# A change to a kernel

A Trainium2 kernel in raw Bass. Each change is traced through the code before it is run; then its result is given, and at the end why.

## The inputs

From the reference program:

~~~python
kernel_name = 'mk_seq_postln_d1_jaxref_r4_63a783'
_drawn_inputs = setup_inputs
def setup_inputs(seed: int=0):
    np.random.seed(seed)
    _w = jnp.asarray
    def _L0_attn_setup():
        import jax, jax.numpy as jnp
        import numpy as np
        import math
        D_MODEL = 256
        NHEAD = 16
        FACTOR = 5
        key = jax.random.key(seed)
        ks = jax.random.split(key, 9)
        d = D_MODEL
        s = 1.0 / math.sqrt(d)
        x = jax.random.normal(ks[0], (2, 512, d), dtype=jnp.float32)
        Wq = jax.random.normal(ks[1], (d, d), dtype=jnp.float32) * s
        bq = jnp.zeros((d,), dtype=jnp.float32)
        Wk = jax.random.normal(ks[2], (d, d), dtype=jnp.float32) * s
        bk = jnp.zeros((d,), dtype=jnp.float32)
        Wv = jax.random.normal(ks[3], (d, d), dtype=jnp.float32) * s
        bv = jnp.zeros((d,), dtype=jnp.float32)
        Wo = jax.random.normal(ks[4], (d, d), dtype=jnp.float32) * s
        bo = jnp.zeros((d,), dtype=jnp.float32)
        return {'x': x, 'Wq': Wq, 'bq': bq, 'Wk': Wk, 'bk': bk, 'Wv': Wv, 'bv': bv, 'Wo': Wo, 'bo': bo}
    _L0_attn_in = _L0_attn_setup()
    def _L0_ffn_setup():
        import jax, jax.numpy as jnp
        import numpy as np
        DIM = 256
        HIDDEN = 768
        SCALE = 1.0 / 127.0
        def _dequant(w_int, dtype):
            return w_int.astype(dtype) * jnp.asarray(SCALE, dtype)
        key = jax.random.key(seed)
        k_x, k_g, k_u, k_d = jax.random.split(key, 4)
        x = jax.random.normal(k_x, (4, 512, DIM), dtype=jnp.float32)
        w_gate = jax.random.randint(k_g, (HIDDEN, DIM), -127, 128, dtype=jnp.int32)
        w_up = jax.random.randint(k_u, (HIDDEN, DIM), -127, 128, dtype=jnp.int32)
        w_down = jax.random.randint(k_d, (DIM, HIDDEN), -127, 128, dtype=jnp.int32)
        return {'x': x, 'w_gate': w_gate, 'w_up': w_up, 'w_down': w_down}
    _L0_ffn_in = _L0_ffn_setup()
    _d = {'L0_attn_x': _L0_attn_in['x'], 'L0_attn_Wq': _L0_attn_in['Wq'], 'L0_attn_bq': _L0_attn_in['bq'], 'L0_attn_Wk': _L0_attn_in['Wk'], 'L0_attn_bk': _L0_attn_in['bk'], 'L0_attn_Wv': _L0_attn_in['Wv'], 'L0_attn_bv': _L0_attn_in['bv'], 'L0_attn_Wo': _L0_attn_in['Wo'], 'L0_attn_bo': _L0_attn_in['bo'], 'L0_ffn_w_gate': _L0_ffn_in['w_gate'], 'L0_ffn_w_up': _L0_ffn_in['w_up'], 'L0_ffn_w_down': _L0_ffn_in['w_down']}
    _x0 = _d['L0_attn_x']
    _d['L0_attn_x'] = jax.random.normal(jax.random.fold_in(jax.random.key(seed), 1), (16, 512, 256), dtype=_x0.dtype)
    del _x0
    return _d
def setup_inputs(seed=0):
    import zlib
    import numpy as np
    out = dict(_drawn_inputs(seed))
    spreads = {'L0_attn_bq': (0.0, 0.1),
     'L0_attn_bk': (0.0, 0.1),
     'L0_attn_bv': (0.0, 0.1),
     'L0_attn_bo': (0.0, 0.1)}
    factors = {}
    for name, (base, spread) in spreads.items():
        noise = np.random.default_rng([zlib.crc32(name.encode()), seed]).standard_normal(out[name].shape)
        drawn = base * np.exp(spread * noise) if base else spread * noise
        out[name] = jnp.asarray(drawn.astype(out[name].dtype))
    for name, factor in factors.items():
        out[name] = (out[name] * factor).astype(out[name].dtype)
    return out
~~~

## The kernel

This version passes the check below. Parts that the changes do not touch are left out, as marked.

~~~python
from contextlib import ExitStack
import numpy as np
import concourse.bass as bass
from concourse import mybir
B, L, DM = 16, 512, 256
H, D = 16, 16
HID = 768
TOP = 31
P = 128
C = DM // P
NT = L // P
HG = P // 32
NG = H // HG
NF = HID // P
VW = 32
PAIRS = H * NT // 2
GP = PAIRS // NG
TILES = 2 * PAIRS
SCALE = float(D) ** -0.5
DEQ = float(np.float32(1.0 / 127.0))
EPS = 1e-5
GONE = -3.0e38
Z = 1.8
ABS_TO_SD = float(np.sqrt(np.pi / 2))
NB = 8
BW = L // NB
# ... lines 27 to 42 stand in the diff
ALU = mybir.AluOpType
ACT = mybir.ActivationFunctionType
def pair_place(j):
    grp, r = divmod(j, GP)
    return grp, r // 2, 2 * (r % 2)
def due(lag, k, first, rest):
    return (k >= lag and not rest) or (k < lag and not first)
def build(nc, xT, x, wqT, wkT, wvT, woT, bq, bk, bv, bo, wgT, wuT, wdT, ident_in, ranks_in, out):
    with ExitStack() as ctx:
        def sb(name, shape, dt=F32):
            return ctx.enter_context(nc.sbuf_tensor(name, shape, dt))
        def ps(name, shape):
            return ctx.enter_context(nc.psum_tensor(name, shape, F32))
        def sem(name):
            return ctx.enter_context(nc.semaphore(name))
        ident = sb("ident", [P, P])
        ones = sb("ones", [1, P])
        wqk = [sb(f"w{n}", [P, C, NG, HG, 32]) for n in "qk"]
        bqk = [sb(f"b{n}", [P, NG]) for n in "qk"]
# ... lines 62 to 65 left out
        wint = sb("wint", [P, 3, C * HID], I32)
# ... lines 67 to 70 left out
        xTs = sb("xTs", [P, C, L])
        xs = sb("xs", [P, NT, DM])
        QKT = [sb(f"{n}T", [P, NG, L]) for n in "QK"]
        V = sb("V", [P, NT, H, VW])
        ctxs = sb("ctxs", [P, NT, H, D])
        ctxr = sb("ctxr", [P, L])
        rden = sb("rden", [P, NT, HG])
        ctxT = sb("ctxT", [P, C, L])
# ... lines 79 to 81 left out
        veps = sb("veps", [P, NT])
        rstd = sb("rstd", [P, NT])
        x1 = sb("x1", [P, NT, DM])
        x1T = sb("x1T", [P, C, L])
        th = sb("th", [P, L])
        hgs = sb("hgs", [P, L])
        hT = sb("hT", [P, NF, L])
# ... lines 89 to 116 stand in the diff
        PT = sb("PT", [P, 2, 2, L])
        S_ps = [ps(f"S_ps{a}", [P, L]) for a in range(2)]
        PT_ps = [ps(f"PT_ps{a}", [P, L]) for a in range(2)]
        ctxT_ps = ps("ctxT_ps", [P, L])
        side_ps = [ps(f"side_ps{a}", [P, L]) for a in range(2)]
        work_ps = ps("work_ps", [P, L])
        w_loaded = sem("w_loaded")
        ffn_loaded = sem("ffn_loaded")
        xT_loaded = sem("xT_loaded")
        x_loaded = sem("x_loaded")
# ... lines 127 to 133 stand in the diff
        s_copied = sem("s_copied")
        max_done = sem("max_done")
# ... lines 136 to 145 stand in the diff
        thr_done = sem("thr_done")
        nmax_done = sem("nmax_done")
        exp_done = sem("exp_done")
        keep_done = sem("keep_done")
        p_done = sem("p_done")
        pT_done = sem("pT_done")
        pT_copied = sem("pT_copied")
# ... lines 153 to 156 left out
        ctx_taken = sem("ctx_taken")
# ... lines 158 to 176 left out
        def wait_apart(eng, s, value):
            eng.wait_ge(s, value)
            eng.nop(nofuse=True)
        @block.sync
        def _(sp):
            def load_xT(b):
                sp.dma_start(xTs[:, :, :], xT[b].rearrange("(c p) t -> p c t", p=P)).then_inc(xT_loaded, 16)
# ... lines 184 to 188 left out
            sp.dma_start(counts[:, :], ranks_in).then_inc(w_loaded, 16)
            sp.wait_ge(pads_zero, 4)
            for w, src in ((0, wqT), (1, wkT)):
                for c in range(C):
                    sp.dma_start(wqk[w][:, c, :, :, 0:D],
                                 src[c * P:(c + 1) * P, :].rearrange("p (g s d) -> p g s d", g=NG, s=HG)
# ... lines 195 to 202 left out
            def steps(b, last):
# ... lines 204 to 211 left out
            with sp.Fori(1, B - 1) as b:
                steps(b, False)
            steps(B - 1, True)
# ... lines 215 to 217 left out
            sp.wait_ge(xT_loaded, 16 * (B + 1))
        @block.scalar
        def _(act):
# ... lines 221 to 225 left out
                              w.rearrange("(c p) n -> p c n", p=P)).then_inc(ffn_loaded, 16)
            def project_copy(G, grp, what):
                act.wait_ge(proj_done, 3 * G + what + 1)
                if what < 2:
                    nc.scalar.activation(QKT[what][:, grp, :], work_ps[:, :], ACT.Identity,
                                         bias=bqk[what][:, grp:grp + 1]).then_inc(proj_copied, 1)
                else:
# ... lines 233 to 275 stand in the diff
                            if not (first and k < TURN + 2):
                                act.wait_ge(pv_done, b * PAIRS + k - TURN - 1)
# ... lines 278 to 286 stand in the diff
                        for i in range(2):
                            act.wait_ge(ctxT_done, b * 2 - 1 + i)
                            nc.scalar.activation(ctxT[:, :, i * 2 * P:(i + 1) * 2 * P]
                                                 .rearrange("p c (n t) -> p n c t", n=2),
                                                 side_ps[i][:, :].rearrange("p (n c t) -> p n c t", n=2, c=C),
                                                 ACT.Copy).then_inc(ctxT_copied, 1)
                    if k == X1_T:
                        for i in range(2):
                            act.wait_ge(x1T_done, b * 2 - 1 + i)
                            nc.scalar.activation(x1T[:, :, i * 2 * P:(i + 1) * 2 * P]
                                                 .rearrange("p c (n t) -> p n c t", n=2),
                                                 side_ps[i][:, :].rearrange("p (n c t) -> p n c t", n=2, c=C),
                                                 ACT.Copy).then_inc(x1T_copied, 1)
                    if k in FFN_SLOTS:
                        act.wait_ge(gate_done, (b - 1) * NF + FFN_SLOTS[k] + 1)
# ... lines 302 to 308 stand in the diff
            with act.Fori(1, B) as b:
                slots(b, False, False)
            slots(B, False, True)
        @block.tensor
        def _(pe):
            def project_products(grp, what):
                if what < 2:
                    for c in range(C):
                        mm = nc.tensor.matmul(work_ps[:, :], wqk[what][:, c, grp, :, :].rearrange("p s d -> p (s d)"),
                                              xTs[:, c, :], start=(c == 0), stop=(c == C - 1))
                else:
                    n = HG * D
                    for t in range(NT):
                        o = work_ps[:, t * n:(t + 1) * n]
                        for c in range(C):
                            nc.tensor.matmul(o, xTs[:, c, t * P:(t + 1) * P], wv[:, c, grp * n:(grp + 1) * n],
                                             start=(c == 0), stop=False)
                        mm = nc.tensor.matmul(o, ones[:, :], bvr[:, grp * n:(grp + 1) * n], start=False, stop=True)
                mm.then_inc(proj_done, 1)
            def scores(T, G, k, first):
                grp, strip, q0 = pair_place(k)
                if k % GP == 0:
# ... lines 331 to 361 stand in the diff
                tr.then_inc(pT_done, 1)
            def values(T0, G, j, first_group):
                grp, strip, q0 = pair_place(j)
                if j % GP == 0:
                    pe.wait_ge(proj_copied, 3 * G + 3)
                    if not first_group:
                        pe.wait_ge(raw_copied, G)
                pe.wait_ge(pT_copied, T0 + 2)
                for n in range(NT):
                    mm = nc.tensor.matmul(ctxT_ps[32 * strip:32 * strip + VW, q0 * P:(q0 + 2) * P],
# ... lines 372 to 380 stand in the diff
            def slots(b, first, rest):
                for k in range(PAIRS):
                    T = b * TILES + 2 * k
# ... lines 384 to 414 stand in the diff
                if k == CTX_T:
                    pe.wait_ge(ctx_taken, b * NG)
                    for i in range(2):
                        for n in range(2):
                            for c in range(C):
                                tr = nc.tensor.transpose(
                                    side_ps[i][:, (n * C + c) * P:(n * C + c + 1) * P],
# ... lines 422 to 424 left out
                if k == OUT_PROJ:
                    for i in range(2):
                        pe.wait_ge(ctxT_copied, b * 2 - 1 + i)
                        for n in range(2):
# ... lines 429 to 433 left out
                            mm = nc.tensor.matmul(o, ones[:, :], bor[:, :], start=False, stop=True)
                        mm.then_inc(oproj_done, 1)
                if k == X1_T:
# ... lines 437 to 443 left out
                if k in FFN_SLOTS:
# ... lines 445 to 449 left out
                    for i, w in enumerate((wg, wu)):
                        for c in range(C):
                            mm = nc.tensor.matmul(side_ps[i][:, :], w[:, c, f * P:(f + 1) * P], x1T[:, c, :],
                                                  start=(c == 0), stop=(c == C - 1))
                    mm.then_inc(gate_done, 1)
                if k == DOWN:
                    pe.wait_ge(h_done, b * NF)
                    for i in range(2):
                        for n in range(2):
                            t = 2 * i + n
                            for f in range(NF):
                                mm = nc.tensor.matmul(side_ps[i][:, n * DM:(n + 1) * DM],
                                                      hT[:, f, t * P:(t + 1) * P], wd[:, f, :],
                                                      start=(f == 0), stop=(f == NF - 1))
                        mm.then_inc(down_done, 1)
# ... lines 465 to 472 stand in the diff
                    project_products(G, what)
            slots(0, True, False)
            pe.wait_ge(ffn_loaded, 16 * 5)
            pe.wait_ge(deq_done, 3)
            with pe.Fori(1, B) as b:
                slots(b, False, False)
            slots(B, False, True)
        @block.vector
        def _(dve):
            steps = [0]
            def mark(ins):
                ins.then_inc(dve_step, 1)
                steps[0] += 1
# ... lines 486 to 550 stand in the diff
                n = 0
                for r in range(4):
                    src = S[:, j % 8, a, :] if r == 0 else W[:, :]
                    if r:
                        dve.wait_ge(general_step, n)
                    nc.vector.max(gtop[:, 8 * r:8 * r + 8], src).then_inc(general_step, 1)
                    n += 1
                    dve.wait_ge(general_step, n)
                    if r < 3:
# ... lines 560 to 576 stand in the diff
                nc.vector.reciprocal(rden[:, :, :], turned[:, :, :, D]).then_inc(rden_done, 1)
                dve.wait_ge(rden_done, G)
                nc.vector.tensor_tensor(ctxs[:, :, grp * HG:(grp + 1) * HG, :], turned[:, :, :, 0:D],
                                        rden[:, :, :].unsqueeze(3).to_broadcast([P, NT, HG, D]),
                                        ALU.mult).then_inc(ctx_taken, 1)
            def residual(b, i, ready, base):
                src = base[:, :, :]
                for h in range(2):
                    dve.wait_ge(ready, b * 2 - 1 + h)
                    nc.vector.tensor_tensor(res[:, 2 * h:2 * h + 2, :],
                                            side_ps[h][:, :].rearrange("p (n d) -> p n d", n=2),
                                            src[:, 2 * h:2 * h + 2, :], ALU.add).then_inc(res_done, 1)
                n0 = (b - 1) * 4 + 2 * i
                for t in range(NT):
                    dve.wait_ge(res_done, n0 + 1 + t // 2)
                    nc.vector.bn_stats(stats[:, t, :], res[:, t, :]).then_inc(stats_done, 1)
                for t in range(NT):
                    wait_apart(dve, stats_done, (b - 1) * 2 * NT + i * NT + t + 1)
                    nc.vector.bn_aggr(mv[:, t, :], stats[:, t, :]).then_inc(mv_done, 1)
            def slots(b, first, rest):
                if not first:
# ... lines 598 to 618 stand in the diff
                        continue
                    if k == OUT_PROJ:
                        dve.wait_ge(x_loaded, b * 16)
                        residual(b, 0, oproj_done, xs)
                    if k - 1 in FFN_SLOTS:
                        n = (b - 1) * NF + FFN_SLOTS[k - 1] + 1
                        dve.wait_ge(th_done, n)
                        nc.vector.scalar_tensor_tensor(out=hgs[:, :], in0=th[:, :], scalar=1.0, in1=side_ps[0][:, :],
                                                       op0=ALU.add, op1=ALU.mult).then_inc(hg_done, 1)
                        dve.wait_ge(hg_done, n)
                        nc.vector.scalar_tensor_tensor(out=hT[:, FFN_SLOTS[k - 1], :], in0=hgs[:, :], scalar=0.5,
                                                       in1=side_ps[1][:, :], op0=ALU.mult,
                                                       op1=ALU.mult).then_inc(h_done, 1)
                    if k == DOWN:
# ... lines 633 to 635 left out
            nc.vector.memset(onesc[:, :], 1.0)
            nc.vector.memset(ones[:, :], 1.0).then_inc(consts_done, 1)
            nc.vector.memset(V[:, :, :, D:VW], 0.0).then_inc(consts_done, 1)
            dve.wait_ge(consts_done, 2)
            nc.vector.memset(V[:, :, :, D:D + 1], 1.0).then_inc(consts_done, 1)
            slots(0, True, False)
            with dve.Fori(1, B) as b:
                slots(b, False, False)
# ... lines 644 to 656 stand in the diff
                    if not (first and k < PROB + 2):
                        pool.wait_ge(pT_done, T0 + a - 3)
                    nc.gpsimd.tensor_tensor(Pm[:, j % 2, a, :], E[:, j % 4, a, :], keep[:, a, :],
                                            ALU.mult).then_inc(p_done, 1)
            def layer_norm(b, i, dst, done):
                n = (b - 1) * 2 + i
                wait_apart(pool, mv_done, (n + 1) * NT)
                nc.gpsimd.tensor_scalar(veps[:, :], mv[:, :, 1], EPS, None, ALU.add).then_inc(ln_step, 1)
                pool.wait_ge(ln_step, 2 * n + 1)
                nc.gpsimd.tensor_tensor(rstd[:, :], veps[:, :], minus_half[:, :], ALU.pow).then_inc(ln_step, 1)
                wait_apart(pool, ln_step, 2 * n + 2)
                for t in range(NT):
                    nc.gpsimd.tensor_scalar(dst[:, t, :], res[:, t, :], mv[:, t, 0:1], rstd[:, t:t + 1],
                                            ALU.subtract, ALU.mult).then_inc(done, 1)
# ... lines 671 to 682 stand in the diff
                        layer_norm(b, 0, x1, x1_done)
                    if k == DOWN + 1:
# ... lines 685 to 694 stand in the diff
                nc.gpsimd.tensor_scalar(w[:, :, :].rearrange("p a n -> p (a n)"), wint[:, i, :], DEQ, None,
                                        ALU.mult).then_inc(deq_done, 1)
            slots(0, True, False)
            with pool.Fori(1, B) as b:
                slots(b, False, False)
            slots(B, False, True)
_INS = ["xT", "x", "wqT", "wkT", "wvT", "woT", "bq", "bk", "bv", "bo", "wgT", "wuT", "wdT", "ident", "ranks"]
def kernel(L0_attn_x, L0_attn_Wq, L0_attn_bq, L0_attn_Wk, L0_attn_bk, L0_attn_Wv, L0_attn_bv, L0_attn_Wo,
           L0_attn_bo, L0_ffn_w_gate, L0_ffn_w_up, L0_ffn_w_down):
    import concourse.bacc as _bacc
    from concourse.bass_utils import run_bass_kernel_spmd as _run
    laid_out = {
        "xT": L0_attn_x.transpose(0, 2, 1), "x": L0_attn_x,
        "wqT": L0_attn_Wq.T, "wkT": L0_attn_Wk.T, "wvT": L0_attn_Wv.T, "woT": L0_attn_Wo.T,
        "bq": L0_attn_bq.reshape(NG, HG, D).transpose(1, 2, 0), "bk": L0_attn_bk.reshape(NG, HG, D).transpose(1, 2, 0),
# ... lines 710 to 716 stand in the diff
    for name in _INS:
        a = np.ascontiguousarray(laid_out[name])
        arrays[f"in_{name}"] = a
        args.append(nc.dram_tensor(f"in_{name}", a.shape, mybir.dt.from_np(a.dtype), kind="ExternalInput").ap())
    out = nc.dram_tensor("out", (B, L, DM), F32, kind="ExternalOutput").ap()
    build(nc, *args, out)
    r = _run(nc, [arrays], core_ids=[0])
    return r.results[0]["out"]
~~~

## The check

Each version is built for the chip and then run in the instruction-level simulator with its race detector on. The run must end, and the outputs must be finite and agree with the reference within bounds. A version can fail by a data race, a semaphore race, a deadlock, NaN or inf, wrong values, a read of memory that it has not written, or a refusal by the build. The simulator fills memory that was never written with NaN and refuses most reads of bytes that still belong to an earlier tile.

## Change 1, to the kernel above

~~~diff
--- before.py
+++ after.py
@@ -27,16 +27,18 @@
 NC = NB * 8
 RANKS = 24
 LEAST = TOP - RANKS
-REMOVE = -1.0e30
-FINISH = 1
-CHECK = 2
-PROB = 3
-TURN = 4
-PV = 5
-CTX_T, OUT_PROJ, X1_T, FFN0, DOWN = 6, 7, 9, 10, 22
+TINY = 1.0e-30
+SPLIT = 1
+FINISH = 2
+CHECK = 3
+PROB = 4
+TURN = 5
+PV = 6
+CTX_T, OUT_PROJ, X1_T, FFN0, DOWN = 7, 8, 10, 11, 23
 FFN_SLOTS = {FFN0 + 2 * f: f for f in range(NF)}
 CTX_SLOT = PV
-PROJ_SLOTS = {6: (0,), 7: (1, 2)}
+PROJ_SLOTS = {1: 0, 3: 1, 5: 2}
+AHEAD = 2
 F32 = mybir.dt.float32
 I32 = mybir.dt.int32
 BF16 = mybir.dt.bfloat16
@@ -89,28 +91,27 @@
         outs = sb("outs", [P, NT, DM])
         S = sb("S", [P, 8, 2, L])
         W = sb("W", [P, L])
-        above = sb("above", [P, 2, L], BF16)
-        remove = sb("remove", [P, P], BF16)
-        junk = sb("junk", [P, 2, L], BF16)
+        Y = sb("Y", [P, 2, L])
+        junk = sb("junk", [P, 4, L], BF16)
         ssum = sb("ssum", [P, 2, 2])
         sabs = sb("sabs", [P, 2, 2])
-        cnt = sb("cnt", [P, 2, 2])
+        cnt = sb("cnt", [P, 4, 2])
         mean = sb("mean", [P, 2])
-        guess = sb("guess", [P, 2])
-        top = sb("top", [P, 4, 2, 8])
+        guess = sb("guess", [P, 2, 2])
+        top = sb("top", [P, 8, 2, 8])
         cand = sb("cand", [P, 2, 2, NB, 8])
         left = sb("left", [P, 2, NC])
         best = sb("best", [P, 2, RANKS])
         hit = sb("hit", [P, 2, RANKS])
         counts = sb("counts", [P, RANKS])
         hidden = sb("hidden", [P, 2])
-        flag = sb("flag", [P, 2, 3, 2])
-        flag_i = sb("flag_i", [1, 4], I32)
+        flag = sb("flag", [P, 2, 2])
+        flag_i = sb("flag_i", [1, 2, 4], I32)
         onesc = sb("onesc", [P, 1])
-        thr = sb("thr", [P, 4, 2])
+        thr = sb("thr", [P, 8, 2])
         gtop = sb("gtop", [P, 32])
         limit = sb("limit", [P, 8, 2])
-        nmax = sb("nmax", [P, 4, 2])
+        nmax = sb("nmax", [P, 8, 2])
         E = sb("E", [P, 4, 2, L])
         keep = sb("keep", [P, 2, L])
         Pm = sb("Pm", [P, 2, 2, L])
@@ -127,7 +128,6 @@
         pads_zero = sem("pads_zero")
         consts_done = sem("consts_done")
         deq_done = sem("deq_done")
-        remove_set = sem("remove_set")
         proj_done = sem("proj_done")
         proj_copied = sem("proj_copied")
         scores_done = sem("scores_done")
@@ -136,10 +136,8 @@
         dve_step = sem("dve_step")
         general_step = sem("general_step")
         abs_done = sem("abs_done")
-        mask_done = sem("mask_done")
-        y_done = sem("y_done")
+        guess_done = sem("guess_done")
         cnt_done = sem("cnt_done")
-        y_used = sem("y_used")
         flag_done = sem("flag_done")
         flag_summed = sem("flag_summed")
         flag_copied = sem("flag_copied")
@@ -233,43 +231,60 @@
                     nc.scalar.activation(V[:, :, grp * HG:(grp + 1) * HG, 0:D],
                                          work_ps[:, 0:NT * HG * D].rearrange("p (n h d) -> p n h d", n=NT, h=HG),
                                          ACT.Copy).then_inc(proj_copied, 1)
-            def scores_and_sums(T, k, first):
+            def copy_scores(T, n, k, first):
                 for a in range(2):
                     act.wait_ge(scores_done, T + a + 1)
                     if not (first and k < 8):
                         act.wait_ge(p_done, T + a - 15)
+                    if not (first and k < 2):
+                        act.wait_ge(guess_done, n - 1)
                     nc.scalar.activation(S[:, k % 8, a, :], S_ps[a][:, :], ACT.Copy,
                                          accum_out=ssum[:, k % 2, a:a + 1]).then_inc(s_copied, 1)
+            def sum_abs(T, k, first):
+                for a in range(2):
+                    act.wait_ge(s_copied, T + a + 1)
                     if not (first and k < 1):
-                        act.wait_ge(cnt_done, T + a - 1)
-                    nc.scalar.activation(junk[:, a, :], S_ps[a][:, :], ACT.Abs,
+                        act.wait_ge(abs_done, T + a - 1)
+                    nc.scalar.activation(junk[:, a, :], S[:, k % 8, a, :], ACT.Abs,
                                          accum_out=sabs[:, k % 2, a:a + 1]).then_inc(abs_done, 1)
-            def count_above(T, k):
-                for a in range(2):
-                    act.wait_ge(mask_done, T + a + 1)
-                    act.wait_ge(abs_done, T + a + 1)
-                    nc.scalar.activation(junk[:, a, :], above[:, a, :], ACT.Copy,
-                                         accum_out=cnt[:, k % 2, a:a + 1]).then_inc(cnt_done, 1)
+            def count_below(T0, n, j, first, k):
+                for a in range(2):
+                    act.wait_ge(guess_done, n + 1)
+                    if not (first and k < SPLIT + 1):
+                        act.wait_ge(cnt_done, T0 + a - 1)
+                    if not (first and k < SPLIT + 4):
+                        act.wait_ge(flag_done, n - 3)
+                    nc.scalar.activation(junk[:, 2 + a, :], S[:, j % 8, a, :], ACT.Sign,
+                                         bias=guess[:, j % 2, a:a + 1], scale=-1.0,
+                                         accum_out=cnt[:, j % 4, a:a + 1]).then_inc(cnt_done, 1)
+            def exponentials(T0, n, j, first, k):
+                for a in range(2):
+                    act.wait_ge(nmax_done, n + 1)
+                    if not (first and k < SPLIT + 4):
+                        act.wait_ge(p_done, T0 + a - 7)
+                    nc.scalar.activation(E[:, j % 4, a, :], S[:, j % 8, a, :], ACT.Exp,
+                                         bias=nmax[:, j % 8, a:a + 1], scale=SCALE).then_inc(exp_done, 1)
             def slots(b, first, rest):
                 for k in range(PAIRS):
                     T = b * TILES + 2 * k
+                    n = b * PAIRS + k
                     if k % GP == CTX_SLOT and not (first and k < GP) and not (rest and k >= GP):
                         act.wait_ge(pv_done, b * PAIRS + k - CTX_SLOT)
                         nc.scalar.activation(ctxr[:, :], ctxT_ps[:, :], ACT.Copy).then_inc(raw_copied, 1)
                     if not rest:
-                        scores_and_sums(T, k, first)
+                        copy_scores(T, n, k, first)
                     if due(CHECK, k, first, rest):
-                        act.wait_ge(flag_summed, b * PAIRS + k - CHECK + 1)
-                        nc.scalar.activation(flag_i[0:1, 2 * (k % 2):2 * (k % 2) + 2], PT_ps[0][0:1, 0:2],
+                        act.wait_ge(flag_summed, n - CHECK + 1)
+                        if not (first and k < CHECK + 2):
+                            act.wait_ge(thr_done, n - CHECK - 1)
+                        nc.scalar.activation(flag_i[0:1, (k - CHECK) % 2, 0:3], work_ps[0:1, 0:3],
                                              ACT.Copy).then_inc(flag_copied, 1)
+                    if due(SPLIT, k, first, rest):
+                        count_below(T - 2, n - 1, (k - 1) % PAIRS, first, k)
                     if not rest:
-                        count_above(T, k)
-                        for a in range(2):
-                            act.wait_ge(nmax_done, b * PAIRS + k + 1)
-                            if not (first and k < 4):
-                                act.wait_ge(p_done, T + a - 7)
-                            nc.scalar.activation(E[:, k % 4, a, :], S[:, k % 8, a, :], ACT.Exp,
-                                                 bias=nmax[:, k % 4, a:a + 1], scale=SCALE).then_inc(exp_done, 1)
+                        sum_abs(T, k, first)
+                    if due(SPLIT, k, first, rest):
+                        exponentials(T - 2, n - 1, (k - 1) % PAIRS, first, k)
                     if due(TURN, k, first, rest):
                         for a in range(2):
                             act.wait_ge(pT_done, T - 2 * TURN + a + 1)
@@ -278,9 +293,8 @@
                             nc.scalar.activation(PT[:, (k - TURN) % 2, a, :], PT_ps[a][:, :],
                                                  ACT.Copy).then_inc(pT_copied, 1)
                     if not rest and k % GP in PROJ_SLOTS:
-                        m = k // GP
-                        for what in PROJ_SLOTS[k % GP]:
-                            project_copy(b * NG + m + 3, (m + 3) % NG, what)
+                        m = k // GP + AHEAD
+                        project_copy(b * NG + m, m % NG, PROJ_SLOTS[k % GP])
                     if first:
                         continue
                     if k == CTX_T:
@@ -302,7 +316,7 @@
                         nc.scalar.activation(th[:, :], side_ps[0][:, :], ACT.Tanh, scale=0.5).then_inc(th_done, 1)
             act.wait_ge(consts_done, 3)
             act.wait_ge(w_loaded, 16 * N_W + 16)
-            for G in range(3):
+            for G in range(AHEAD):
                 for what in range(3):
                     project_copy(G, G, what)
             slots(0, True, False)
@@ -331,31 +345,29 @@
                     pe.wait_ge(proj_copied, 3 * G + 2)
                 for a in range(2):
                     if not (first and k == 0):
-                        pe.wait_ge(y_used, T + a - 1)
+                        pe.wait_ge(s_copied, T + a - 1)
                     lo = 32 * strip
                     q = (q0 + a) * P
                     nc.tensor.matmul(S_ps[a][:, :], QKT[0][lo:lo + D, grp, q:q + P], QKT[1][lo:lo + D, grp, :],
                                      start=True, stop=True, tile_position=(lo, 0)).then_inc(scores_done, 1)
-            def remove_above(T):
-                for a in range(2):
-                    pe.wait_ge(mask_done, T + a + 1)
-                    pe.wait_ge(abs_done, T + a + 1)
-                    nc.tensor.matmul(S_ps[a][:, :], remove[:, :], above[:, a, :], start=False, stop=True,
-                                     skip_group_check=True).then_inc(y_done, 1)
-            def sum_flags(n, k, first):
-                pe.wait_ge(flag_done, n + 1)
-                if not (first and k < 5):
-                    pe.wait_ge(pT_copied, 2 * n - 4)
-                for i in range(3):
-                    mm = nc.tensor.matmul(PT_ps[0][0:1, 0:2], onesc[:, :], flag[:, k % 2, i, :],
-                                          start=(i == 0), stop=(i == 2))
+            def sum_flags(b, k, first, rest):
+                pe.wait_ge(flag_done, b * PAIRS + k - CHECK + 1)
+                m, r = divmod(k, GP)
+                projected = 0 if rest else 3 * m + sum(r > slot for slot in PROJ_SLOTS)
+                pe.wait_ge(proj_copied, 3 * (b * NG + AHEAD) + projected)
+                turned = m if r > CTX_SLOT else m - 1
+                if not first or turned > 0:
+                    pe.wait_ge(ctx_taken, b * NG + turned)
+                c = (k - CHECK) % 2
+                nc.tensor.matmul(work_ps[0:1, 0:2], onesc[:, :], flag[:, c, :], start=True, stop=True)
+                for a in range(2):
+                    mm = nc.tensor.matmul(work_ps[0:1, 2:3], onesc[:, :], flag[:, c, a:a + 1],
+                                          start=(a == 0), stop=(a == 1))
                 mm.then_inc(flag_summed, 1)
-            def turn(T0, n, j, a, first, k):
+            def turn(T0, j, a, first, k):
                 pe.wait_ge(p_done, T0 + a + 1)
                 if not (first and k == TURN):
                     pe.wait_ge(pT_copied, T0 + a - 1)
-                if a == 0:
-                    pe.wait_ge(flag_copied, n)
                 for i in range(NT):
                     tr = nc.tensor.transpose(PT_ps[a][:, i * P:(i + 1) * P],
                                              Pm[:, j % 2, a, i * P:(i + 1) * P], ident[:, :])
@@ -372,9 +384,10 @@
                                           V[:, n, grp * HG + strip, :], PT[:, j % 2, :, n * P:(n + 1) * P],
                                           start=(n == 0), stop=(n == NT - 1), tile_position=(0, 32 * strip))
                 mm.then_inc(pv_done, 1)
-            def turn_context(G):
+            def turn_context(G, flags_out, rest):
                 pe.wait_ge(raw_copied, G)
-                pe.wait_ge(proj_copied, 3 * (G + 3))
+                pe.wait_ge(proj_copied, 3 * (G + AHEAD + 1) if not rest else 3 * (G + AHEAD))
+                pe.wait_ge(flag_copied, flags_out)
                 for n in range(NT):
                     tr = nc.tensor.transpose(work_ps[:, n * P:(n + 1) * P], ctxr[:, n * P:(n + 1) * P], ident[:, :])
                 tr.then_inc(turned_done, 1)
@@ -384,31 +397,26 @@
                     n = b * PAIRS + k
                     if not rest:
                         scores(T, b * NG + k // GP, k, first)
-                    if due(CHECK, k, first, rest):
-                        sum_flags(n - CHECK, k, first)
-                    if rest:
-                        flags_out = b * PAIRS - 1 + min(k, 1)
-                    else:
-                        flags_out = n - CHECK + 1
-                    if due(TURN, k, first, rest):
-                        turn(T - 2 * TURN, flags_out, (k - TURN) % PAIRS, 0, first, k)
-                    if not rest:
-                        remove_above(T)
-                    if due(TURN, k, first, rest):
-                        turn(T - 2 * TURN, flags_out, (k - TURN) % PAIRS, 1, first, k)
+                    flags_out = b * PAIRS if rest and k >= CHECK else n - CHECK + 1
+                    for a in range(2):
+                        if due(TURN, k, first, rest):
+                            turn(T - 2 * TURN, (k - TURN) % PAIRS, a, first, k)
+                        if a == 0 and due(CHECK, k, first, rest):
+                            sum_flags(b, k, first, rest)
                     if due(PV, k, first, rest):
                         values(T - 2 * PV, b * NG + (k - PV) // GP, (k - PV) % PAIRS, first and k == PV)
                     if k % GP == CTX_SLOT and not (first and k < GP) and not (rest and k >= GP):
-                        turn_context(b * NG + k // GP)
+                        turn_context(b * NG + k // GP, flags_out, rest)
                     if not rest and k % GP in PROJ_SLOTS:
-                        m = k // GP
-                        for what in PROJ_SLOTS[k % GP]:
-                            if what == 0:
-                                if not (first and m == 0):
-                                    pe.wait_ge(ctx_taken, b * NG + m)
-                                pe.wait_ge(xT_loaded, (b + 1 + (m > 0)) * 16)
-                            pe.wait_ge(proj_copied, (b * NG + m + 3) * 3 + what)
-                            project_products((m + 3) % NG, what)
+                        m, what = k // GP, PROJ_SLOTS[k % GP]
+                        if what == 0:
+                            if not (first and m < 2):
+                                pe.wait_ge(ctx_taken, b * NG + m - 1)
+                            pe.wait_ge(xT_loaded, (b + 1 + (m + AHEAD >= NG)) * 16)
+                        if not (first and k < CHECK):
+                            pe.wait_ge(flag_copied, flags_out)
+                        pe.wait_ge(proj_copied, (b * NG + m + AHEAD) * 3 + what)
+                        project_products((m + AHEAD) % NG, what)
                     if not first:
                         tail(b, k)
             def tail(b, k):
@@ -465,8 +473,7 @@
             pe.wait_ge(consts_done, 3)
             pe.wait_ge(w_loaded, 16 * N_W + 16)
             pe.wait_ge(xT_loaded, 16)
-            pe.wait_ge(remove_set, 2)
-            for G in range(3):
+            for G in range(AHEAD):
                 for what in range(3):
                     if G + what:
                         pe.wait_ge(proj_copied, 3 * G + what)
@@ -486,65 +493,55 @@
                 return steps[0]
             def row_max(T, k, a):
                 wait_apart(dve, s_copied, T + a + 1)
-                nc.vector.max(top[:, k % 4, a, :], S[:, k % 8, a, :]).then_inc(max_done, 1)
-            def finish(T, k, between):
-                c, sorted_to = k % 2, [0, 0]
+                nc.vector.max(top[:, k % 8, a, :], S[:, k % 8, a, :]).then_inc(max_done, 1)
+            def guess_threshold(T, k):
+                dve.wait_ge(abs_done, T + 2)
+                m = mark(nc.vector.tensor_scalar(mean[:, :], ssum[:, k % 2, :], 1.0 / L, None, ALU.mult))
+                dve.wait_ge(dve_step, m)
+                nc.vector.scalar_tensor_tensor(out=guess[:, k % 2, :], in0=sabs[:, k % 2, :],
+                                               scalar=Z * ABS_TO_SD / L, in1=mean[:, :],
+                                               op0=ALU.mult, op1=ALU.add).then_inc(guess_done, 1)
+            y_written, cand_written = [0, 0], [0, 0]
+            def below(T0, n, j, a, first, k):
+                dve.wait_ge(guess_done, n + 1)
+                if cand_written[a]:
+                    dve.wait_ge(dve_step, cand_written[a])
+                y_written[a] = mark(nc.vector.scalar_tensor_tensor(
+                    out=Y[:, a, :], in0=S[:, j % 8, a, :], scalar=guess[:, j % 2, a:a + 1], in1=S[:, j % 8, a, :],
+                    op0=ALU.is_lt, op1=ALU.mult))
+            def candidates(j, a):
+                for g in range(NB):
+                    dve.wait_ge(dve_step, y_written[a])
+                    mx = nc.vector.max(cand[:, j % 2, a, g, :], Y[:, a, g * BW:(g + 1) * BW])
+                cand_written[a] = mark(mx)
+            def finish(T0, j, cands, between):
+                c, sorted_to = j % 2, list(cands)
                 for r in range(3):
                     for a in range(2):
                         src = cand[:, c, a, :, :].rearrange("p g e -> p (g e)") if r == 0 else left[:, a, :]
-                        if r == 0:
-                            wait_apart(dve, y_used, T + a + 1)
-                        else:
+                        if sorted_to[a]:
                             dve.wait_ge(dve_step, sorted_to[a])
                         sorted_to[a] = mark(nc.vector.max(best[:, a, 8 * r:8 * r + 8], src))
-                    if r == 2:
-                        between(2)
-                        break
-                    for a in range(2):
+                    between()
+                    for a in range(2 if r < 2 else 0):
                         src = cand[:, c, a, :, :].rearrange("p g e -> p (g e)") if r == 0 else left[:, a, :]
                         dve.wait_ge(dve_step, sorted_to[a])
                         sorted_to[a] = mark(nc.vector.match_replace(
                             out=left[:, a, :], in_to_replace=best[:, a, 8 * r:8 * r + 8], in_values=src,
                             imm_value=GONE))
-                    between(r)
+                    if r < 2:
+                        between()
                 h = mark(nc.vector.tensor_reduce(hidden[:, :], cand[:, c, :, :, 7], mybir.AxisListType.X, ALU.max))
                 for a in range(2):
-                    dve.wait_ge(cnt_done, T + a + 1)
+                    dve.wait_ge(cnt_done, T0 + a + 1)
                     dve.wait_ge(dve_step, sorted_to[a])
                     sorted_to[a] = mark(nc.vector.scalar_tensor_tensor(
-                        out=hit[:, a, :], in0=counts[:, :], scalar=cnt[:, c, a:a + 1], in1=best[:, a, :],
-                        op0=ALU.is_equal, op1=ALU.mult, accum_out=thr[:, k % 4, a:a + 1]))
-                mark(nc.vector.tensor_scalar(flag[:, c, 0, :], cnt[:, c, :], float(LEAST), None, ALU.is_lt))
-                mark(nc.vector.tensor_scalar(flag[:, c, 1, :], cnt[:, c, :], float(TOP), None, ALU.is_ge))
-                between(3)
-                dve.wait_ge(dve_step, max(steps[0], h))
-                nc.vector.tensor_tensor(flag[:, c, 2, :], hidden[:, :], thr[:, k % 4, :],
-                                        ALU.is_gt).then_inc(flag_done, 1)
-            def split(T, k, first, step):
-                if step < 2:
-                    row_max(T, k, step)
-                if step == 2:
-                    dve.wait_ge(abs_done, T + 2)
-                    m = mark(nc.vector.tensor_scalar(mean[:, :], ssum[:, k % 2, :], 1.0 / L, None, ALU.mult))
-                    dve.wait_ge(dve_step, m)
-                    g = mark(nc.vector.scalar_tensor_tensor(out=guess[:, :], in0=sabs[:, k % 2, :],
-                                                            scalar=Z * ABS_TO_SD / L, in1=mean[:, :],
-                                                            op0=ALU.mult, op1=ALU.add))
-                    split.guess = g
-                if step == 3:
-                    for a in range(2):
-                        if not (first and k == 0):
-                            dve.wait_ge(cnt_done, T + a - 1)
-                            dve.wait_ge(y_done, T + a - 1)
-                        dve.wait_ge(dve_step, split.guess)
-                        nc.vector.tensor_scalar(above[:, a, :], S[:, k % 8, a, :], guess[:, a:a + 1], None,
-                                                ALU.is_ge).then_inc(mask_done, 1)
-            def candidates(T, k):
-                for a in range(2):
-                    wait_apart(dve, y_done, T + a + 1)
-                    for g in range(NB):
-                        mx = nc.vector.max(cand[:, k % 2, a, g, :], S_ps[a][:, g * BW:(g + 1) * BW])
-                    mx.then_inc(y_used, 1)
+                        out=hit[:, a, :], in0=counts[:, :], scalar=cnt[:, j % 4, a:a + 1], in1=best[:, a, :],
+                        op0=ALU.is_equal, op1=ALU.mult, accum_out=thr[:, j % 8, a:a + 1]))
+                between()
+                dve.wait_ge(dve_step, max(sorted_to[1], h))
+                nc.vector.scalar_tensor_tensor(out=flag[:, c, :], in0=hidden[:, :], scalar=TINY, in1=thr[:, j % 8, :],
+                                               op0=ALU.max, op1=ALU.is_gt).then_inc(flag_done, 1)
             def general(j, a):
                 dve.drain()
                 dve.sem_clear(general_step)
@@ -560,17 +557,18 @@
                         nc.vector.match_replace(out=W[:, :], in_to_replace=gtop[:, 8 * r:8 * r + 8], in_values=src,
                                                 imm_value=GONE).then_inc(general_step, 1)
                         n += 1
-                nc.vector.tensor_copy(thr[:, j % 4, a:a + 1], gtop[:, TOP - 1:TOP]).then_inc(general_step, 1)
+                nc.vector.tensor_copy(thr[:, j % 8, a:a + 1], gtop[:, TOP - 1:TOP]).then_inc(general_step, 1)
                 dve.wait_ge(general_step, n + 1)
                 dve.drain()
-            def check(n, k):
-                j = (k - CHECK) % PAIRS
+            def check(n, j):
                 wait_apart(dve, flag_copied, n + 1)
-                for a in range(2):
-                    flagged = dve.value_load(flag_i[0:1, 2 * (k % 2) + a:2 * (k % 2) + a + 1], min_val=0, max_val=3 * P)
-                    with dve.If(flagged > 0):
-                        general(j, a)
-                nc.vector.tensor_copy(limit[:, j % 8, :], thr[:, j % 4, :]).then_inc(thr_done, 1)
+                either = dve.value_load(flag_i[0:1, j % 2, 2:3], min_val=0, max_val=2 * P)
+                with dve.If(either > 0):
+                    for a in range(2):
+                        flagged = dve.value_load(flag_i[0:1, j % 2, a:a + 1], min_val=0, max_val=P)
+                        with dve.If(flagged > 0):
+                            general(j, a)
+                nc.vector.tensor_copy(limit[:, j % 8, :], thr[:, j % 8, :]).then_inc(thr_done, 1)
             def normalise(grp, G):
                 turned = work_ps[:, :].rearrange("p (n h v) -> p n h v", n=NT, h=HG)
                 dve.wait_ge(turned_done, G)
@@ -598,21 +596,34 @@
                     dve.drain()
                     dve.sem_clear(dve_step)
                 steps[0] = 0
+                y_written[:] = cand_written[:] = [0, 0]
                 for k in range(PAIRS):
                     T = b * TILES + 2 * k
+                    n = b * PAIRS + k
                     m = k // GP
-                    def between(step):
-                        if not rest:
-                            split(T, k, first, step)
+                    cands = list(cand_written)
+                    split_pair = (T - 2, n - 1, (k - 1) % PAIRS)
+                    split_due = due(SPLIT, k, first, rest)
+                    def long_step(i):
+                        if i < 2 and split_due:
+                            below(*split_pair, i, first, k)
+                        if 2 <= i < 4 and not rest:
+                            row_max(T, k, i - 2)
+                        if 4 <= i and split_due:
+                            candidates(split_pair[2], i - 4)
+                    at = [0]
+                    def between():
+                        long_step(at[0])
+                        at[0] += 1
                     if due(FINISH, k, first, rest):
-                        finish(T - 2, (k - FINISH) % PAIRS, between)
+                        finish(T - 2 * FINISH, (k - FINISH) % PAIRS, cands, between)
                     else:
-                        for step in range(4):
-                            between(step)
+                        for i in range(6):
+                            between()
                     if due(CHECK, k, first, rest):
-                        check(b * PAIRS + k - CHECK, k)
+                        check(n - CHECK, (k - CHECK) % PAIRS)
                     if not rest:
-                        candidates(T, k)
+                        guess_threshold(T, k)
                     if k % GP == CTX_SLOT and not (first and m == 0) and not (rest and m > 0):
                         normalise((m + 3) % NG, b * NG + m)
                     if first:
@@ -644,13 +655,14 @@
             slots(B, False, True)
         @block.gpsimd
         def _(pool):
-            def probabilities(T0, n, j, first, k):
+            def keep_top(T0, n, j, first, k):
                 for a in range(2):
                     wait_apart(pool, thr_done, n + 1)
                     if not (first and k == PROB):
                         wait_apart(pool, p_done, T0 + a - 1)
                     nc.gpsimd.tensor_scalar(keep[:, a, :], S[:, j % 8, a, :], limit[:, j % 8, a:a + 1], None,
                                             ALU.is_ge).then_inc(keep_done, 1)
+            def probabilities(T0, j, first, k):
                 for a in range(2):
                     pool.wait_ge(keep_done, T0 + a + 1)
                     pool.wait_ge(exp_done, T0 + a + 1)
@@ -671,12 +683,14 @@
             def slots(b, first, rest):
                 for k in range(PAIRS):
                     T = b * TILES + 2 * k
+                    if due(PROB, k, first, rest):
+                        keep_top(T - 2 * PROB, b * PAIRS + k - PROB, (k - PROB) % PAIRS, first, k)
                     if not rest:
                         wait_apart(pool, max_done, T + 2)
-                        nc.gpsimd.tensor_scalar(nmax[:, k % 4, :], top[:, k % 4, :, 0], -SCALE, None,
+                        nc.gpsimd.tensor_scalar(nmax[:, k % 8, :], top[:, k % 8, :, 0], -SCALE, None,
                                                 ALU.mult).then_inc(nmax_done, 1)
                     if due(PROB, k, first, rest):
-                        probabilities(T - 2 * PROB, b * PAIRS + k - PROB, (k - PROB) % PAIRS, first, k)
+                        probabilities(T - 2 * PROB, (k - PROB) % PAIRS, first, k)
                     if first:
                         continue
                     if k == OUT_PROJ + 1:
@@ -685,10 +699,6 @@
                         pool.wait_ge(stored, 16 * b)
                         layer_norm(b, 1, outs, out_done)
             nc.gpsimd.memset(minus_half[:, :], -0.5)
-            nc.gpsimd.memset(remove[:, :], 0.0).then_inc(remove_set, 1)
-            pool.wait_ge(remove_set, 1)
-            nc.gpsimd.affine_select(out=remove[:, :], in_=remove[:, :], compare_op=ALU.not_equal, fill=REMOVE,
-                                    base=0, pattern=[[-1, P]], channel_multiplier=1).then_inc(remove_set, 1)
             nc.gpsimd.memset(outs[:, :, :], 0.0).then_inc(stored, 16)
             pool.wait_ge(ffn_loaded, 16 * 5)
             for i, w in enumerate((wg, wu, wd)):
@@ -710,7 +720,7 @@
         "bv": L0_attn_bv, "bo": L0_attn_bo,
         "wgT": L0_ffn_w_gate.T, "wuT": L0_ffn_w_up.T, "wdT": L0_ffn_w_down.T,
         "ident": np.eye(P, dtype=np.float32),
-        "ranks": np.tile(np.arange(TOP - 1, LEAST - 1, -1, dtype=np.float32), (P, 1)),
+        "ranks": np.tile(L - 2 * np.arange(TOP - 1, LEAST - 1, -1, dtype=np.float32), (P, 1)),
     }
     nc = _bacc.Bacc("TRN2", target_bir_lowering=False, num_devices=1)
     arrays, args = {}, []
~~~

### Trace

1. Hunks in order:
- Constants: REMOVE gives way to TINY. SPLIT=1, and the lags become FINISH 2, CHECK 3, PROB 4, TURN 5, PV 6. PROJ_SLOTS becomes {1:0, 3:1, 5:2} and AHEAD=2.
- Buffers: `above` and `remove` go, `Y` arrives. `junk` and `cnt` grow to 4, `guess` to 2; `top`, `thr` and `nmax` to 8. `flag` becomes [P,2,2] and `flag_i` [1,2,4].
- Semaphores: `guess_done` replaces mask_done, y_done, y_used and remove_set.
- ACT: sums split into `copy_scores` and `sum_abs`; `count_below` uses Sign. The flag copy now reads `work_ps[0:1, 0:3]`.
- PE: `scores` waits on s_copied. `remove_above` goes. `sum_flags` moves from PT_ps[0] to the work_ps bank. `turn_context` and the projections gain flag_copied waits.
- DVE: new `guess_threshold` and `below`; `candidates`, `finish` and `check` rewritten.
- Pool: `keep_top` is split out; the `remove` set-up goes.
- Host: ranks become L - 2*rank.

2. Sizes: PAIRS=32, GP=8, NG=4. SBUF growth per partition: Y +4096, junk +2048, above -2048, remove -256, plus small items, about 4 KiB. Some allocations are left out, so no total can be formed.

3. Does the count match the ranks? sum of sign(guess - s) = below - above = 512 - 2*above without ties, and ranks are `L - 2 * np.arange(...)`. A count outside the list makes thr 0, and `max(hidden, TINY) > thr` flags it. A guess that hides entries is flagged through `hidden`. The arithmetic holds.

4. Are the rings deep enough?
- `guess[k%2]`: rewritten after `dve.wait_ge(abs_done, T + 2)`; sum_abs(k) follows count_below(k-1) on ACT's FIFO, so the reader of pair k-2 is past.
- `cnt[j%4]`: `act.wait_ge(flag_done, n - 3)`. At slot 5 the argument n is 4, so the wait is 1: pair 0 is finished.
- `flag_i`: at slot 5, thr_done ≥ 1, so pair 0's value_load is past.
- `top`, `S`, `nmax` (8 deep): copy_scores waits p_done T+a-15, which is pair k-8.
- `Y` is protected by cand_written; `cand` alternates with j%2, and `cands` is captured before the slot's own candidates.

5. Does the chain close into a deadlock? PE slot k sum_flags needs flag_done for pair k-3 (DVE slot k-1). That finish needs cnt_done for pair k-3 (ACT slot k-2). ACT slot k count_below(k-1) needs DVE slot k-1's guess, issued after check(k-4), which needs ACT slot k-1's flag copy. Every edge goes to an earlier slot or an earlier place in the same slot. No cycle appears in the printed lines.

6. work_ps against projections and context. At r=4 in batch 0, `projected` is 2, so proj_copied ≥ 8 = 6+2, which is slot 3's copy. In the rest pass, 3*(64+2)=198 equals 6+16*12. For ctx_taken: batch 0 turns context at slots 14, 22 and 30, giving 3; batch 1 at r ≤ 6 waits 4-1=3. turn_context and the projections wait `flag_copied, flags_out`. These owners of the bank are ordered.

7. Two groups in one bank: the second `start=True` on column 2 clears bits over the bank, but columns 0 and 1 are finished. Column 2's a=1 product adds, its bit being set. The Trainium skill's PSUM page says the clear touches bits, not data, so the sums survive.

8. What orders one slot's sum_flags after the previous slot's flag copy? Both use `work_ps[0:1, 0:3]`, which is not doubled, and `sum_flags` has no flag_copied wait of its own. In a middle slot k the preceding `turn(..., a=0)` waits `pT_copied, T0 + a - 1`, pair k-6's first copy. ACT issues that in slot k-1 after slot k-1's flag copy, and the Trainium skill calls ACT's queue strict FIFO. So slots 6 onward, all of b=1..15 and the rest pass k=0..2 are covered.

9. The first trips of batch 0:
- k=3: first sum_flags, nothing before it.
- k=4: no turn yet, but PE slot 3's projection waited `flag_copied, flags_out` = 3-3+1 = 1. Ordered.
- k=5: pair 2's flags are written; pair 1's flags, summed in PE slot 4, are read by ACT slot 4. Turn is due, but `if not (first and k == TURN)` skips pT_copied. Slot 4 is no projection slot. What else could order it?

10. Each wait before that matmul:
- scores: s_copied ≥ 9 and 10, given by copy_scores(4), which stands before the flag copy in ACT slot 4.
- turn a=0: p_done ≥ 1, Pool slot 4. It rests on thr_done ≥ 1 (check(0), flag_copied 1), max_done 10 (so s_copied 10) and exp_done 1 (ACT slot 2).
- flag_done ≥ 3: finish(2) in DVE slot 4. Its waits are cnt_done 5 and 6 (ACT slot 3), guess_done 4 and s_copied 9 and 10. check(1), which waits flag_copied 2, comes after finish(2) increments flag_done.
- proj_copied ≥ 8: ACT slot 3. ctx_taken: skipped, as first and turned = -1.
None reaches flag_copied 2.

11. Step 10's exp_done place checked: exponentials for pair 0 run in ACT slot 1, as SPLIT=1, so it is ACT slot 1, not 2. The conclusion is unchanged: both precede slot 4's flag copy.

12. So at batch 0, k=5, the PE write of `work_ps[0:1, 0:2]` and ACT's read of `work_ps[0:1, 0:3]` for pair 1 have no order in either direction: a write after read in one bank and quadrant. In the old code scores waited y_used, whose DVE increment followed check's flag_copied wait; that removal opened the hole. In time the copy likely ends well before, so values may come out right, but no semaphore says so.

13. Remaining places. `keep_top` before nmax waits only on earlier work. S_ps is now read by ACT alone, and scores waits s_copied for it. V and QKT rewrites two groups ahead follow pv_done and scores_done waits on ACT. Sync's xT reload waits are left out and cannot be judged.

14. Weighing: the arithmetic, rings and deadlock order hold. The one fault is the unordered reuse of the flag columns in work_ps at slot 5 of batch 0. It lacks an order on every schedule, so a detector that follows semaphores should report it early. The forecast is a data race; the doubt is whether the detector needs the accesses to overlap in time.

Verdict before the run: it fails with a data race (chance of passing: 17 in 100).

### Result

The version failed with a data race.

~~~text
PsumBankConflict: PSUM bank conflict (core 0): PE WRITE(work_ps) and the earlier Activation READ(work_ps) both use PSUM bank 7, partitions 0-31, and nothing orders them: the earlier instruction is Activation instruction #46 and engine PE is only synchronized with Activation instructions through #45.
Prior Instruction I-224 : ACT Activation wait:S[flag_summed]>=2 out=[dt.int32@flag_i_set+4:[[8, 1], [1, 3]]] in=[dt.float32@work_ps_set:[[512, 1], [1, 3]], 0, 1, 0] func=ActivationFunctionType.Copy  update:S[flag_copied]++1
Current Instruction I-2962 :  PE Matmult wait:S[proj_copied]>=8 out=[dt.float32@work_ps_set:[[512, 1], [1, 2]]] in=[dt.float32@flag_set:[[4, 128], [1, 2]], dt.float32@onesc_set:[[1, 128], [1, 1]]] start_tensor_calc=True stop_tensor_calc=True tile_size=(128, 32) tile_position=(0, 0) 
~~~

## Trying a fix

Steps 9 to 12 found this. The message's PE write, after `proj_copied` >= 8, is slot 5's first `sum_flags` matmul; the Activation read, waiting `flag_summed` >= 2, is slot 4's flag copy, #46, while PE is synchronized only through #45. `sum_flags` must wait for the preceding `flag_copied`.

~~~diff
--- before.py
+++ after.py
@@ -353,4 +353,6 @@
             def sum_flags(b, k, first, rest):
                 pe.wait_ge(flag_done, b * PAIRS + k - CHECK + 1)
+                if not (first and k == CHECK):
+                    pe.wait_ge(flag_copied, b * PAIRS + k - CHECK)
                 m, r = divmod(k, GP)
                 projected = 0 if rest else 3 * m + sum(r > slot for slot in PROJ_SLOTS)
~~~

At slot 5 the new wait asks for `flag_copied` 2, exactly the copy that must finish first; every later slot counts likewise. That copy belongs to ACT's preceding slot and needs only sums and thresholds from slots before PE's present one, so no cycle closes. No buffer grows. The left-out sync lines, and a second fault that the early stop may have hidden, carry the remaining doubt. Chance of passing: 82 in 100.

The patched version passed the check.

The run confirms that the added wait orders the flag columns, and the check found no further fault behind the first stop; the patched version was not run on a chip. The patch cures the fault: the wait is exact at slot 5 of batch 0 and repeats an order that other waits already give in the remaining slots. It gives up no part of the change, and the printed code shows no second place to mend.

## Why change 1 failed

The deciding rule is the message's: accesses by two engines to one PSUM bank and the same 32-partition quadrant must be ordered, by a wait or a chain of waits. Before the change the sums stood in `PT_ps[0]`. There `scores` waited for `y_used`, and from slot 4 of batch 0 the first `turn` of a slot also carried `pe.wait_ge(flag_copied, n)`; the change took both waits out.

Chip harm is unclear. The Trainium skill's PSUM page says an overlapping TensorE write and ScalarE read in one bank and quadrant raise an error, and that the read mostly returns wrong data. Nothing in the code forbids the overlap, but before it writes PE waits for `flag_done` 3, which DVE raises only at the end of the next pair's `finish`.

The trace in hindsight. The forecast of the unpatched version was right. Steps 8 to 10 decided it: they limited the hole to batch 0, k=5, and step 10 listed the PE waits and found none that reaches the copy.

One false step: step 10 says "exp_done 1 (ACT slot 2)". Step 11 corrects this and the finding stands.

Step 14's doubt, whether the detector needs overlap in time, is settled: it objects that "nothing orders them". Step 12's "the copy likely ends well before" is a guess that the result does not test. Step 13 leaves the xT reload open, on left-out lines. The patched version's pass supports step 5's finding of no deadlock in simulation.

To carry over. When a change takes out waits around a PSUM region that one engine writes and another reads on each trip, list the writer's remaining waits, and list those of the first trips separately, because a guard such as `first and k == TURN` can skip the only remaining wait that orders the reuse.
